# A change to a kernel

A Trainium2 kernel in Tile for eight cores. Each change is traced through the code before it is run; then its result is given, and at the end why.

## The inputs

From the reference program:

~~~python
kernel_name = 'mk_conv_seq_d1_conv_nhwc256_79adce'
def setup_float32(seed: int = 0):
    np.random.seed(seed)
    _w = jnp.asarray
    def _rec_inputs():
        import jax
        import jax.numpy as jnp
        _gk = jax.random.key(0)
        x = -0.0002928 + 1 * jax.random.normal(jax.random.fold_in(_gk, 1), (4, 64, 64, 256), jnp.float32)
        return x
    x = _rec_inputs()
    def _L0_conv_setup():
        import jax, jax.numpy as jnp
        import numpy as np
        key = jax.random.key(0)
        ks = jax.random.split(key, 8)
        B, W, H, C = (4, 64, 64, 256)
        C2 = C // 2
        s = 0.05
        x = jax.random.normal(ks[0], (B, W, H, C), dtype=jnp.float32)
        Wq = jax.random.normal(ks[1], (C, C2), dtype=jnp.float32) * s
        bq = jax.random.normal(ks[2], (C2,), dtype=jnp.float32) * s
        Wk = jax.random.normal(ks[3], (C, C2), dtype=jnp.float32) * s
        bk = jax.random.normal(ks[4], (C2,), dtype=jnp.float32) * s
        Wv = jax.random.normal(ks[5], (C, C), dtype=jnp.float32) * s
        bv = jax.random.normal(ks[6], (C,), dtype=jnp.float32) * s
        gamma = jnp.array([0.5], dtype=jnp.float32)
        return {'x': x, 'Wq': Wq, 'bq': bq, 'Wk': Wk, 'bk': bk, 'Wv': Wv, 'bv': bv, 'gamma': gamma}
    _L0_conv_all = _L0_conv_setup()
    _L0_conv_in = {k: v for k, v in _L0_conv_all.items() if k in ('Wq', 'bq', 'Wk', 'bk', 'Wv', 'bv', 'gamma', )}
    del _L0_conv_all
    return {
        "x": x,
        "L0_conv_Wq": _L0_conv_in["Wq"],
        "L0_conv_bq": _L0_conv_in["bq"],
        "L0_conv_Wk": _L0_conv_in["Wk"],
        "L0_conv_bk": _L0_conv_in["bk"],
        "L0_conv_Wv": _L0_conv_in["Wv"],
        "L0_conv_bv": _L0_conv_in["bv"],
        "L0_conv_gamma": _L0_conv_in["gamma"],
    }
def setup_inputs():
    return {k: jnp.asarray(v).astype(jnp.bfloat16) for k, v in setup_float32(0).items()}
~~~

## The kernel

This version passes the check below.

~~~python
from contextlib import ExitStack
from concourse import bass, masks, mybir
from concourse import replica_groups as RG
from concourse.libnrt import PhysicalAddress
F32 = mybir.dt.float32
I32 = mybir.dt.int32
BF16 = mybir.dt.bfloat16
ACTF = mybir.ActivationFunctionType
ALU = mybir.AluOpType
AX = mybir.AxisListType
ET = mybir.EngineType
CHUNKS = [(0, 512), (512, 512), (1024, 512), (1536, 256), (1792, 256)]
NP = 19
SUMLAG = 3
SPREAD = 3
S_MIN = 2.0**-80
S_MAX = 2.0**100
def input_shard_spec():
    return {"x": (("core_a", "core_b"), None, None, None)}
def _peer(arm, r):
    base = arm.logical - arm.logical % 8
    me = RG.logical_to_physical_core_id(arm.logical, arm.node_id_4)
    to = RG.logical_to_physical_core_id(base + r, arm.node_id_4)
    pa = PhysicalAddress.from_phys(to)
    mask = RG.get_dma_mask_from_physical(me, to)
    return dict(pid=pa.pnc, routing_id=arm.pa.rid, dma_engine_mask=mask)
def _n_engines(arm, src, dst):
    base = arm.logical - arm.logical % 8
    a = RG.logical_to_physical_core_id(base + src, arm.node_id_4)
    b = RG.logical_to_physical_core_id(base + dst, arm.node_id_4)
    return bin(RG.get_dma_mask_from_physical(a, b)).count("1")
def kernel(tc, ins, outs):
    nc = tc.nc
    x, out = ins["x"], outs[0]
    xf = x[:, :, :, :].flatten()
    nch = len(CHUNKS)
    h_v = nc.vector.partition_id() % 2
    slot_v = [h_v, 1 - h_v]
    h_a = nc.scalar.partition_id() % 2
    slot_a = [h_a, 1 - h_a]
    with (
        tc.sbuf_pool(name="const", bufs=1) as cp,
        tc.sbuf_pool(name="work", bufs=1) as wp,
        ExitStack() as main,
    ):
        ones = cp.tile([128, 512], BF16, name="ones")
        nc.vector.memset(ones[:], 1.0)
        one1 = cp.tile([1, 1], F32, name="one1")
        nc.vector.memset(one1[:], 1.0)
        ident = cp.tile([128, 128], BF16, name="ident")
        masks.make_identity(nc, ident[:])
        so = cp.tile([128, 2, 16, 128], BF16, name="so")
        xT = cp.tile([128, 2, 8, 2, 128], BF16, name="xT")
        xsrc = xf.rearrange("(c g k j e) -> c g k j e", c=128, g=2, k=2, j=8)
        xr = cp.tile([128, 2, 2, 1024], BF16, name="xr")
        xrsrc = xf.rearrange("(c g a k e) -> c g a k e", c=128, g=2, a=2, k=2)
        wqk = cp.tile([128, 2, 256], BF16, name="wqk")
        wv = cp.tile([128, 2, 256], BF16, name="wv")
        bqk = cp.tile([128, 256], BF16, name="bqk")
        bvt = cp.tile([128, 2], BF16, name="bvt")
        gam = cp.tile([128, 1], BF16, name="gam")
        bvf = cp.tile([128, 2], F32, name="bvf")
        gamf = cp.tile([128, 1], F32, name="gamf")
        tiny = cp.tile([128, 1], F32, name="tiny")
        nc.gpsimd.memset(tiny[:], 1e-35)
        sh = cp.tile([128, 1], F32, name="sh")
        tl = cp.tile([1, 1], F32, name="tl")
        for arm in tc.SwitchCoreId([ET.SP], n=128):
            k = arm.logical % 2
            for g in range(2):
                for j0 in range(0, 8, 4):
                    nc.sync.dma_start_transpose(
                        out=xT[:, g, j0 : j0 + 4].rearrange("p j k c -> p (j k) c"),
                        in_=xsrc[:, g, k, j0 : j0 + 4, :].rearrange("c j e -> c (j e)"),
                    )
        def load_w(dst, name):
            nc.scalar.dma_start(out=dst, in_=ins[name][:, :].rearrange("(k p) d -> p k d", p=128))
        load_w(wqk[:, :, 128:256], "L0_conv_Wk")
        nc.scalar.dma_start(out=bqk[:, 128:256], in_=ins["L0_conv_bk"][:].partition_broadcast(128))
        load_w(wqk[:, :, 0:128], "L0_conv_Wq")
        nc.scalar.dma_start(out=bqk[:, 0:128], in_=ins["L0_conv_bq"][:].partition_broadcast(128))
        load_w(wv[:], "L0_conv_Wv")
        nc.gpsimd.dma_start(
            out=bvt[:], in_=ins["L0_conv_bv"][:].rearrange("(k p) -> p k", p=128), allow_slow_non_contiguous=True
        )
        nc.gpsimd.dma_start(out=gam[:], in_=ins["L0_conv_gamma"][:].partition_broadcast(128))
        nc.scalar.activation(out=tl[:], in_=one1[:], func=ACTF.Exp)
        Q = cp.tile([128, 16, 128], BF16, name="Q")
        Ks = cp.tile([128, 128], BF16, name="Ks")
        Ko, Kr = [cp.tile([128, 2, 8, 128], BF16, name=f"K{o}") for o in "or"]
        Vo, Vr = [cp.tile([128, 2, 4, 2, 256], BF16, name=f"V{o}") for o in "or"]
        wl = CHUNKS[-1][1]
        units = [(ci, 0, 2, 0, CHUNKS[ci][1]) for ci in range(nch - 2)]
        units += [(nch - 2, g, 1, 0, CHUNKS[-2][1]) for g in range(2)]
        units += [(nch - 1, 0, 1, 0, wl), (nch - 1, 1, 1, 0, 128), (nch - 1, 1, 1, 128, 64), (nch - 1, 1, 1, 192, 64)]
        recv = [cp.tile([128, 8, gn, cw], BF16, name=f"recv{i}") for i, (_, _, gn, _, cw) in enumerate(units)]
        lim = cp.tile([128, 16], F32, name="lim")
        flag = cp.tile([128, 16], BF16, name="flag")
        fall = cp.tile([128, 8, 16], BF16, name="fall")
        fint = cp.tile([128, 1], I32, name="fint")
        def kt(rho):
            return (Kr if rho // 8 % 2 else Ko)[:, rho // 16, rho % 8, :]
        def vt(rho):
            return (Vr if rho // 16 else Vo)[:, rho // 8 % 2, rho % 8 // 2, rho % 2, :]
        Qf = Q[:].rearrange("c j d -> c (j d)")
        ov = ovs = out[:, :, :, :].rearrange("b w h c -> b (w h c)").rearrange(
            "b (c g a k n) -> c b k g a n", c=128, g=2, a=2, k=2
        )
        with tc.collective(
            replica_groups=[list(range(8))],
            shared_outs=[Kr[:], Vr[:], fall[:]] + [t[:] for t in recv],
            sems=3 + len(units),
        ) as cc, tc.manual_schedule(engines={ET.PE, ET.DVE, ET.Activation}):
            early_t, early_p = ExitStack(), ExitStack()
            tp = early_t.enter_context(tc.psum_pool(name="early_t", bufs=4))
            qp = early_p.enter_context(tc.psum_pool(name="early_p", bufs=4, side="right"))
            def ps_t(shape, dt=F32):
                return tp.tile(shape, dt, name="t", tag="t", bufs=4)
            def ps_p(shape, dt=F32):
                return qp.tile(shape, dt, name="q", tag="q", bufs=4)
            def ps_e(shape, dt=F32):
                return pe.tile(shape, dt, name="e", tag="e", bufs=2)
            def ps_a(shape, dt=F32):
                return pa.tile(shape, dt, name="a", tag="a", bufs=2)
            warm = ps_t([128, 512])
            for i in range(6):
                nc.tensor.matmul(warm[:], lhsT=ones[:, 0:128], rhs=ones[:], start=True, stop=True)
            bb = bqk[:].rearrange("c (a d) -> c a d", a=2)
            def proj(ps, g, js, c0, c1):
                for i, j in enumerate(js):
                    for k in range(2):
                        nc.tensor.matmul(
                            ps[:, i, :],
                            lhsT=xT[:, g, j, k, :],
                            rhs=wqk[:, k, c0:c1],
                            start=k == 0,
                            stop=k == 1,
                        )
            def kput(ps, g, j0, nj):
                nc.vector.tensor_tensor(
                    out=Ko[:, bass.ds(slot_v[g], 1), j0 : j0 + nj, :].rearrange("c o j d -> c (o j) d"),
                    in0=ps,
                    in1=bb[:, 1:2, :].to_broadcast([128, nj, 128]),
                    op=ALU.add,
                )
            def qput(ps, g, q):
                i0 = g * 8 + 4 * q
                nc.vector.tensor_tensor(
                    out=Q[:, i0 : i0 + 4, :], in0=ps, in1=bb[:, 0:1, :].to_broadcast([128, 4, 128]), op=ALU.add
                )
            def qproj(g, q):
                ps = ps_a([128, 4, 128])
                proj(ps, g, range(4 * q, 4 * q + 4), 0, 128)
                qput(ps[:], g, q)
            def vproj(jp, e, dve=False, alloc=ps_a):
                ps = alloc([128, 2, 256])
                for jj in range(2):
                    for k in range(2):
                        nc.tensor.matmul(
                            ps[:, jj, :],
                            lhsT=wv[:, k, e * 128 : (e + 1) * 128],
                            rhs=xT[:, :, 2 * jp + jj, k, :],
                            start=k == 0,
                            stop=k == 1,
                        )
                jl = 2 * jp % 4
                dst = Vo[:, bass.ds((slot_v if dve else slot_a)[jp // 2], 1), jl : jl + 2, e, :].rearrange(
                    "p o j c -> p (o j) c"
                )
                if dve:
                    nc.vector.tensor_scalar(
                        out=dst, in0=ps[:], scalar1=bvf[:, e : e + 1], scalar2=None, op0=ALU.add
                    )
                else:
                    nc.scalar.activation(out=dst, in_=ps[:], func=ACTF.Identity, bias=bvt[:, e : e + 1])
            def send_k():
                for arm in tc.SwitchCoreId([ET.Pool], n=128):
                    r = arm.logical % 8
                    for i in range(2):
                        cc.remote_dma(Kr[:, i], Ko[:, 1 - i], remote_sem=cc.sems[0], **_peer(arm, r ^ 1))
                    cc.wait_inc(cc.sems[0], 2 * _n_engines(arm, r ^ 1, r), acquire=[Kr[:]])
            def send_v():
                for arm in tc.SwitchCoreId([ET.Pool], n=128):
                    r = arm.logical % 8
                    for i in range(2):
                        cc.remote_dma(Vr[:, i], Vo[:, 1 - i], remote_sem=cc.sems[1], **_peer(arm, r ^ 1))
                    for a in range(2):
                        nc.gpsimd.dma_start(out=xr[:, :, a, :], in_=xrsrc[:, :, a, r % 2, :])
                    cc.wait_inc(cc.sems[1], 2 * _n_engines(arm, r ^ 1, r), acquire=[Vr[:]])
            mx = wp.tile([128, 1], BF16, name="mx")
            m1 = wp.tile([1, 1], BF16, name="m1")
            nshift = cp.tile([128, 1], F32, name="nshift")
            def kproj(g, q):
                ps = ps_p([128, 4, 128])
                proj(ps, g, range(4 * q, 4 * q + 4), 128, 256)
                kput(ps[:], g, 4 * q, 4)
                return ps
            psk = kproj(0, 0)
            psq = ps_p([128, 4, 128])
            proj(psq, 0, range(4), 0, 128)
            nc.vector.tensor_tensor(out=Ks[:], in0=psk[:, 0, :], in1=bb[:, 1, :], op=ALU.add)
            qput(psq[:], 0, 0)
            kproj(0, 1)
            psq = ps_p([128, 4, 128])
            proj(psq, 0, range(4, 8), 0, 128)
            pse = ps_t([128, 512])
            nc.tensor.matmul(pse[:], lhsT=Ks[:], rhs=Qf[:, 0:512], start=True, stop=True)
            nc.vector.reduce_max(out=mx[:], in_=pse[:], axis=AX.X)
            nc.vector.tensor_copy(out=bvf[:], in_=bvt[:])
            qput(psq[:], 0, 1)
            v00 = ps_p([128, 2, 256])
            psk = ps_p([128, 4, 128])
            proj(psk, 1, range(4), 128, 256)
            kput(psk[:], 1, 0, 4)
            vproj(0, 0, alloc=lambda shape: v00)
            vproj(0, 1, alloc=ps_t)
            psm = ps_t([1, 128], BF16)
            nc.tensor.transpose(out=psm[:], in_=mx[:], identity=ident[:])
            nc.vector.reduce_max(out=m1[:], in_=psm[:], axis=AX.X)
            psk = ps_p([128, 4, 128])
            proj(psk, 1, range(4, 8), 128, 256)
            kput(psk[:], 1, 4, 4)
            send_k()
            psb = ps_p([128, 1])
            vproj(1, 0, alloc=ps_p)
            nc.tensor.matmul(psb[:], lhsT=ones[0:1, 0:128], rhs=m1[:], start=True, stop=True)
            nc.vector.tensor_scalar(out=sh[:], in0=psb[:], scalar1=-2.0, scalar2=80.0, op0=ALU.mult, op1=ALU.add)
            nc.vector.tensor_scalar(out=nshift[:], in0=psb[:], scalar1=-1.0, scalar2=16.0, op0=ALU.mult, op1=ALU.add)
            nc.vector.tensor_tensor(out=nshift[:], in0=nshift[:], in1=sh[:], op=ALU.min)
            vproj(1, 1, True, alloc=ps_p)
            early_t.close()
            pe = main.enter_context(tc.psum_pool(name="pe", bufs=2))
            fill = [
                lambda: None,
                lambda: (vproj(2, 0, True), qproj(1, 0)),
                lambda: vproj(2, 1, True),
                lambda: vproj(3, 0, True),
                lambda: (vproj(3, 1, True), send_v()),
                lambda: qproj(1, 1),
                lambda: nc.vector.tensor_copy(out=gamf[:], in_=gam[:]),
            ]
            steps = []
            for ci, (n0, w) in enumerate(CHUNKS):
                T = 1024 // w
                for t in range(0, 32, T):
                    steps.append((ci, n0, w, T, t))
            P, acc, acs, pair, rinv = {}, {}, {}, {}, {}
            sfin = {}
            todo = []
            def emit_e(i):
                ci, n0, w, T, t = steps[i]
                ps = ps_e([128, T, w])
                for u in range(T):
                    nc.tensor.matmul(ps[:, u, :], lhsT=kt(t + u), rhs=Qf[:, n0 : n0 + w], start=True, stop=True)
                p = wp.tile([128, T, w], BF16, name="p", tag="p", bufs=NP)
                nc.scalar.activation(out=p[:], in_=ps[:], func=ACTF.Exp, bias=nshift[:, 0:1], scale=1.0)
                P[i] = p
                if t // T % 2:
                    todo.append((i + (4 if i < 12 else 0), i))
            def fold(cur, m, w, dt):
                while m > 1:
                    m //= 2
                    nxt = wp.tile([128, m, w], dt, name="part", tag=f"part{m}{dt}", bufs=1)
                    nc.vector.tensor_tensor(out=nxt[:], in0=cur[:, 0:m, :], in1=cur[:, m : 2 * m, :], op=ALU.add)
                    cur = nxt
                return cur
            def emit_adds(i):
                ci, n0, w, T, t = steps[i]
                j = t // T
                p = P[i]
                pr = wp.tile([128, T, w], BF16, name="pr", tag="pr", bufs=2)
                nc.vector.tensor_tensor(out=pr[:], in0=P[i - 1][:], in1=p[:], op=ALU.add)
                if j == 1:
                    pair[ci] = pr
                    return
                if j == 3:
                    acs[ci] = wp.tile([128, T, w], F32, name="acs", tag="acs", bufs=2)
                src = pair[ci] if j == 3 else acs[ci]
                if ci == nch - 1 and t + T >= 32 - 2 * T:
                    if t + T < 32:
                        nc.vector.tensor_tensor(out=acs[ci][:], in0=src[:], in1=pr[:], op=ALU.add)
                        early = fold(acs[ci], T, w, F32)
                        acs[ci] = early
                    else:
                        late = fold(pr, T, w, BF16)
                        sb = wp.tile([128, 1, w], BF16, name="fold", tag="fold1", bufs=2)
                        nc.vector.tensor_tensor(out=sb[:], in0=src[:], in1=late[:], op=ALU.add)
                        sfin[i + 4] = (ci, sb, w)
                    return
                nc.vector.tensor_tensor(out=acs[ci][:], in0=src[:], in1=pr[:], op=ALU.add)
                if t + T == 32:
                    cur, m = acs[ci], T
                    while m > 1:
                        m //= 2
                        nxt = wp.tile([128, m, w], BF16 if m == 1 else F32, name="fold", tag=f"fold{m}", bufs=2)
                        nc.vector.tensor_tensor(out=nxt[:], in0=cur[:, 0:m, :], in1=cur[:, m : 2 * m, :], op=ALU.add)
                        cur = nxt
                    sfin[i + (4 if ci < SPREAD else 3)] = (ci, cur, w)
            def emit_sum(ci, sb, w):
                ps = ps_e([128, 2, 512])
                nb, b0 = w // 128, CHUNKS[ci][0] // 128
                for b in range(nb):
                    nc.tensor.matmul(
                        ps[:, 1, b : b + 1], lhsT=sb[:, 0, b * 128 : (b + 1) * 128], rhs=ones[:, 0:1],
                        start=True, stop=True,
                    )
                r = wp.tile([128, w], F32, name="rinv", tag="rinv", bufs=2)
                rinv[ci] = r
                sums = lim[:, b0 : b0 + nb]
                if ci < SPREAD or ci == nch - 1:
                    nc.vector.tensor_scalar(out=sums, in0=ps[:, 1, 0:nb], scalar1=1e-35, scalar2=None, op0=ALU.add)
                else:
                    nc.scalar.activation(out=sums, in_=ps[:, 1, 0:nb], func=ACTF.Identity, bias=tiny[:, 0:1])
                col = wp.tile([128, nb], F32, name="col")
                nc.vector.reciprocal(out=col[:], in_=sums)
                if ci < SPREAD:
                    row = nc.dram_tensor(f"row{ci}", [w], F32)
                    nc.gpsimd.dma_start(
                        out=row[:].rearrange("(b p) -> p b", p=128), in_=col[:], allow_slow_non_contiguous=True
                    )
                    nc.gpsimd.dma_start(out=r[:], in_=row[:].partition_broadcast(128))
                    return
                hi = wp.tile([128, nb, 128], BF16, name="hi", tag="hi", bufs=2)
                lo = wp.tile([128, nb, 128], BF16, name="lo", tag="lo", bufs=2)
                for b in range(nb):
                    nc.vector.tensor_scalar(
                        out=hi[:, b, :], in0=ident[:], scalar1=col[:, b : b + 1], scalar2=None, op0=ALU.mult
                    )
                for b in range(nb):
                    nc.vector.scalar_tensor_tensor(
                        out=lo[:, b, :], in0=ident[:], scalar=col[:, b : b + 1], in1=hi[:, b, :],
                        op0=ALU.mult, op1=ALU.subtract,
                    )
                spread.append((i + 2, ci, hi, lo, r, w))
            spread = []
            def emit_spread():
                _, ci, hi, lo, r, w = spread.pop()
                ps = ps_e([128, 2, 512])
                nc.tensor.matmul(ps[:, 0, 0:w], lhsT=ones[:, 0:128], rhs=hi[:], start=True, stop=False)
                nc.tensor.matmul(ps[:, 0, 0:w], lhsT=ones[:, 0:128], rhs=lo[:], start=False, stop=True)
                nc.scalar.copy(out=r[:], in_=ps[:, 0, 0:w])
                if ci == nch - 1:
                    send_flag()
            def send_flag():
                ok = wp.tile([128, 2, 16], F32, name="ok")
                nc.vector.tensor_scalar(out=ok[:, 0, :], in0=lim[:], scalar1=S_MIN, scalar2=None, op0=ALU.is_ge)
                nc.vector.tensor_scalar(out=ok[:, 1, :], in0=lim[:], scalar1=S_MAX, scalar2=None, op0=ALU.is_le)
                okm = wp.tile([128, 1], F32, name="okm")
                nc.vector.tensor_reduce(out=okm[:], in_=ok[:], axis=AX.XY, op=ALU.min)
                nc.vector.tensor_scalar(
                    out=flag[:], in0=okm[:].to_broadcast([128, 16]), scalar1=0.5, scalar2=None, op0=ALU.is_lt
                )
                sem = cc.sems[2 + len(units)]
                cc.remote_dma_broadcast_einops(fall[:], flag[:], remote_sem=sem, repeat="R p f -> S p R f")
                cc.wait_inc(sem, 16, acquire=[fall[:]])
            def put_out(ui, ps, c0, w):
                ci, g0, gn, u0, _ = units[ui]
                n0 = CHUNKS[ci][0] + c0
                a0, nn = n0 // 1024, n0 % 1024
                o = wp.tile([128, gn, w], F32, name="o", tag="o", bufs=2)
                nc.vector.scalar_tensor_tensor(
                    out=o[:], in0=ps, scalar=gam[:, 0:1],
                    in1=rinv[ci][:, c0 : c0 + w].unsqueeze(1).to_broadcast([128, gn, w]),
                    op0=ALU.mult, op1=ALU.mult,
                )
                nc.vector.tensor_tensor(
                    out=recv[ui][:, 0, :, c0 - u0 : c0 - u0 + w], in0=o[:],
                    in1=xr[:, g0 : g0 + gn, a0, nn : nn + w], op=ALU.add,
                )
            def finish_unit(ui):
                ci, g0, gn, c0, w = units[ui]
                n0 = CHUNKS[ci][0] + c0
                rc = recv[ui]
                a0, nn = n0 // 1024, n0 % 1024
                put_out(ui, acc[ui][:, 0:gn, 0:w], c0, w)
                final = ui >= len(units) - 4
                for arm in tc.SwitchCoreId([ET.Pool, ET.SP] + ([ET.Activation] if final else []), n=128):
                    r = arm.logical % 8
                    if r != 0:
                        cc.remote_dma(rc[:, r], rc[:, 0], remote_sem=cc.sems[2 + ui], **_peer(arm, 0))
                    else:
                        cc.wait_inc(
                            cc.sems[2 + ui],
                            sum(_n_engines(arm, s, 0) for s in range(1, 8)),
                            acquire=[rc[:, 1:8]],
                        )
                        for g in range(gn):
                            for k in range(2):
                                eng = nc.scalar if final and k else nc.sync
                                eng.dma_start(
                                    out=ov[:, :, k, g0 + g, a0, nn : nn + w],
                                    in_=rc[:, :, g, :].rearrange("c (b k) n -> c b k n", k=2)[:, :, k, :],
                                )
            av = []
            for ui, (ci, g0, gn, c0, cw) in enumerate(units):
                av += [(i, ui, c0, cw) for i, s in enumerate(steps) if s[0] == ci]
            def emit_av(a):
                i, ui, c0, cw = av[a]
                ci, g0, gn, u0, uw = units[ui]
                T, t = steps[i][3], steps[i][4]
                if t == 0:
                    acc[ui] = ps_e([128, 2, 512]) if c0 else ps_a([128, 2, 512])
                for u in range(T):
                    for g in range(g0, g0 + gn):
                        nc.tensor.matmul(
                            acc[ui][:, g - g0, 0:cw],
                            lhsT=vt(t + u)[:, g * 128 : (g + 1) * 128],
                            rhs=P[i][:, u, c0 : c0 + cw],
                            start=(t + u == 0),
                            stop=(t + u == 31),
                        )
                if t + T == 32:
                    finish_unit(ui)
            n = len(steps)
            a = done = 0
            def advance(to):
                nonlocal a, done
                while a < len(av) and done < to:
                    done += units[av[a][1]][2] * av[a][3] / (2 * CHUNKS[units[av[a][1]][0]][1])
                    emit_av(a)
                    a += 1
            for i in range(n):
                emit_e(i)
                if i in sfin:
                    emit_sum(*sfin.pop(i))
                if i == 1:
                    early_p.close()
                    pa = main.enter_context(tc.psum_pool(name="pa", bufs=2, side="right"))
                if i < len(fill):
                    fill[i]()
                while todo and todo[0][0] <= i:
                    emit_adds(todo.pop(0)[1])
                lag = 5 if i < 12 else 6 if i < 22 else 7 if i < 32 else 8 if i < 42 else 9
                if spread and i >= spread[0][0]:
                    advance(i + 0.5 - lag)
                    emit_spread()
                advance(i + 1 - lag)
            advance(n - 9 + SUMLAG)
            emit_sum(*sfin.popitem()[1])
            advance(n - 4.5)
            emit_spread()
            advance(n)
            fm = wp.tile([128, 1], BF16, name="fm")
            nc.vector.tensor_reduce(out=fm[:], in_=fall[:], axis=AX.XY, op=ALU.max)
            psf = ps_e([1, 1])
            nc.tensor.matmul(psf[:], lhsT=fm[:], rhs=ones[:, 0:1], start=True, stop=True)
            nc.vector.tensor_scalar(out=fint[0:1, :], in0=psf[:], scalar1=0.5, scalar2=None, op0=ALU.is_gt)
        redo = nc.values_load(
            fint[0:1, 0:1], min_val=0, max_val=1, skip_runtime_bounds_check_because="a comparison's 0 or 1"
        )
        with tc.If(redo > 0):
            every = nc.dram_tensor("every", [8, 128, 2, 2048], BF16)
            xv = xr[:].rearrange("c g a (i d) -> c g (a i) d", d=128)
            with tc.For_i(0, 16, 1) as i:
                qd = wp.tile([128, 128], BF16, name="qd")
                nc.vector.tensor_copy(out=qd[:], in_=Q[:, bass.ds(i, 1), :].rearrange("c o d -> c (o d)"))
                mxs = wp.tile([128, 4], F32, name="mxs")
                sums = wp.tile([128, 4], F32, name="sums")
                nmax = wp.tile([128, 1], F32, name="nmax")
                tot = wp.tile([128, 1], F32, name="tot")
                pn = [wp.tile([128, 1024], BF16, name="p", tag="p", bufs=NP) for _ in range(4)]
                def energies(k):
                    ps = pe.tile([128, 2, 512], F32, name="e", tag="e", bufs=2)
                    for u in range(2):
                        kh = (Kr if k % 2 else Ko)[:, k // 2, 4 * u : 4 * u + 4, :].rearrange("c j d -> c (j d)")
                        nc.tensor.matmul(ps[:, u, :], lhsT=qd[:], rhs=kh, start=True, stop=True)
                    return ps
                for k in range(4):
                    nc.vector.tensor_reduce(out=mxs[:, k : k + 1], in_=energies(k)[:], axis=AX.XY, op=ALU.max)
                nc.vector.tensor_reduce(out=tot[:], in_=mxs[:], axis=AX.X, op=ALU.max)
                nc.vector.tensor_scalar(out=nmax[:], in0=tot[:], scalar1=-1.0, scalar2=None, op0=ALU.mult)
                for k in range(4):
                    nc.scalar.activation(
                        out=pn[k][:], in_=energies(k)[:].rearrange("p u m -> p (u m)"), func=ACTF.Exp,
                        bias=nmax[:, 0:1], scale=1.0, accum_out=sums[:, k : k + 1],
                    )
                rs = wp.tile([128, 1], F32, name="rs")
                nc.vector.tensor_reduce(out=tot[:], in_=sums[:], axis=AX.X, op=ALU.add)
                nc.vector.reciprocal(out=rs[:], in_=tot[:])
                for k in range(4):
                    nc.vector.tensor_scalar(
                        out=pn[k][:], in0=pn[k][:], scalar1=rs[:, 0:1], scalar2=None, op0=ALU.mult
                    )
                av = pa.tile([128, 2, 512], F32, name="a", tag="a", bufs=2)
                for k in range(4):
                    tp = pe.tile([128, 8, 128], BF16, name="e", tag="e", bufs=2)
                    for u in range(8):
                        nc.tensor.transpose(out=tp[:, u, :], in_=pn[k][:, u * 128 : (u + 1) * 128], identity=ident[:])
                    pt = wp.tile([128, 8, 128], BF16, name="p", tag="p", bufs=NP)
                    nc.scalar.copy(out=pt[:], in_=tp[:])
                    for u in range(8):
                        rho = 8 * k + u
                        for g in range(2):
                            nc.tensor.matmul(
                                av[:, g, 0:128],
                                lhsT=vt(rho)[:, g * 128 : (g + 1) * 128],
                                rhs=pt[:, u, :],
                                start=rho == 0,
                                stop=rho == 31,
                            )
                ag = wp.tile([128, 2, 128], F32, name="ag")
                nc.vector.tensor_scalar(
                    out=ag[:], in0=av[:, :, 0:128], scalar1=gamf[:, 0:1], scalar2=None, op0=ALU.mult
                )
                nc.vector.tensor_tensor(
                    out=so[:, :, bass.ds(i, 1), :].rearrange("c g o d -> c g (o d)"),
                    in0=ag[:],
                    in1=xv[:, :, bass.ds(i, 1), :].rearrange("c g o d -> c g (o d)"),
                    op=ALU.add,
                )
            sf = so.rearrange("c g i d -> c g (i d)")
            with tc.collective(replica_groups=[list(range(8))], shared_outs=[every[:]], sems=1) as c2:
                c2.remote_dma_broadcast_einops(
                    every[:], sf, remote_sem=c2.sems[0], repeat="R c g n -> S R c g n"
                )
                c2.wait_inc(c2.sems[0], 16, acquire=[every[:]])
            ea = every[:].rearrange("r c g (a n) -> r c g a n", a=2)
            for r in range(8):
                for g in range(2):
                    nc.gpsimd.dma_start(
                        out=ovs[:, r // 2, r % 2, g, :, :], in_=ea[r, :, g, :, :]
                    )
~~~

## The check

Each version is built for the chip and then run in the instruction-level simulator with its race detector on. The run must end, and the outputs must be finite and agree with the reference within bounds. A version can fail by a data race, a semaphore race, a deadlock, NaN or inf, wrong values, a read of memory that it has not written, or a refusal by the build. The simulator fills memory that was never written with NaN and refuses most reads of bytes that still belong to an earlier tile. Tile gives a tile its slot at its first write; tiles of one tag take their slots in the order in which the code first writes them, while other ready work may be reordered; a deadlock over slots is found when the kernel is built.

## Change 1, to the kernel above

~~~diff
--- before.py
+++ after.py
@@ -203,8 +203,8 @@
             kproj(0, 1)
             psq = ps_p([128, 4, 128])
             proj(psq, 0, range(4, 8), 0, 128)
-            pse = ps_t([128, 512])
-            nc.tensor.matmul(pse[:], lhsT=Ks[:], rhs=Qf[:, 0:512], start=True, stop=True)
+            pse = ps_t([128, 256])
+            nc.tensor.matmul(pse[:], lhsT=Ks[:], rhs=Qf[:, 0:256], start=True, stop=True)
             nc.vector.reduce_max(out=mx[:], in_=pse[:], axis=AX.X)
             nc.vector.tensor_copy(out=bvf[:], in_=bvt[:])
             qput(psq[:], 0, 1)
@@ -430,7 +430,7 @@
                     fill[i]()
                 while todo and todo[0][0] <= i:
                     emit_adds(todo.pop(0)[1])
-                lag = 5 if i < 12 else 6 if i < 22 else 7 if i < 32 else 8 if i < 42 else 9
+                lag = 5 if i < 12 else 6 if i < 22 else 7 if i < 32 else 8 if i < 42 else 9 if i < 58 else 8.5
                 if spread and i >= spread[0][0]:
                     advance(i + 0.5 - lag)
                     emit_spread()
~~~

### Trace

1. Hunk 1: `pse` (PSUM, tag "t") shrinks from [128, 512] to [128, 256], and its matmul reads `Qf[:, 0:256]` instead of `0:512`. `reduce_max` into `mx` follows. Hunk 2: for `i` in 58..63, `lag` becomes 8.5 instead of 9. This moves the calls `advance(i + 0.5 - lag)` and `advance(i + 1 - lag)`, hence where the AV matmuls, `finish_unit`, `put_out` and the remote sends stand relative to `emit_spread`.

2. Hunk 1, operands. Does every byte read have a writer? `Qf[:, 0:256]` is Q indices 0 and 1, written by `qput(psq[:], 0, 0)` before the matmul. `Ks` is written by the add from `psk[:, 0, :]`. The output is 256 fp32 = 1 KiB in one bank with `start=True`, and `reduce_max` reads exactly `pse[:]`. The Trainium skill's PSUM page clears bits over the whole bank for such a matmul; nothing else accumulates in this tile. Tag "t" already holds 2 KiB tiles such as `warm`, so the slot is unchanged.

3. Hunk 1, values. Is a smaller sample for the shift dangerous? Softmax is invariant to the shift. Weights of 0.05 over 256 channels give q and k near 0.8, so an energy has deviation near 0.64*sqrt(128) = 7.2. The maximum of 32768 samples instead of 65536 drops by a unit or so. `nshift` is min(16-m, 80-2m), so with m near 35 exponents stay far below the fp32 limit, and sums lie well inside `S_MIN`..`S_MAX`. Were they outside, `flag` would take the `tc.If(redo > 0)` path. This closes on values.

4. Hunk 2, step numbering. Chunks of 512 have T = 2 and 16 steps each: 0..47. Chunks of 256 have T = 4 and 8 steps each: chunk 3 is 48..55, chunk 4 is 56..63; `n` = 64. Units 0..2 add 1 to `done` per entry. Units 3 and 4 (gn 1, cw 256, chunk 256) add 256/512 = 0.5 per entry, 8 entries each. Unit 3 therefore finishes when `done` becomes 52.

5. Trips before the change point. At i = 57 the lag is 9, `advance(49)`: `done` = 49, two entries of unit 3 emitted (steps 48, 49). All increments are exact binary fractions.

6. When does chunk 3's reciprocal row come into being? Step 55 has `t // T` = 7, odd, so `todo` gets (55, 55) and `emit_adds(55)` runs at i = 55. There t+T = 32 and ci = 3 is not below `SPREAD`, so `sfin[58]` is set. At i = 58 `emit_sum` makes `r`, stores `rinv[ci] = r`, and appends `spread.append((i + 2, ...))` with 60. For ci = 3 nothing in `emit_sum` writes `r`; its only write is `nc.scalar.copy(out=r[:], in_=ps[:, 0, 0:w])` in `emit_spread`.

7. New trips. i = 58: `advance(50.5)`, five entries of unit 3 in all. i = 59: `advance(51.5)`, seven entries, `done` = 51.5. i = 60: `spread[0][0]` is 60, so the branch first runs `advance(60 + 0.5 - 8.5)` = `advance(52.0)`. As 51.5 < 52, the eighth entry (step 55) is emitted, t+T = 32, and `finish_unit(3)` runs here, before `emit_spread()`.

8. Was that so before? With lag 9, `done` at the end of i = 59 was 51. At i = 60 `advance(51.5)` emitted only the seventh entry, then came `emit_spread`, then `advance(52)` finished unit 3. The half step has swapped the order.

9. What does the swapped order read? `finish_unit(3)` calls `put_out`, whose DVE `scalar_tensor_tensor` takes `in1=rinv[ci][:, c0 : c0 + w]`. That tile object exists, so Python does not fail, but no instruction has written it. A tile gets its slot at its first write, and that copy is traced later. Dependencies follow the written order, so the copy is at best ordered after this read; no edge makes the read wait for it. Earlier contents in that slot would be chunk 1's row, another tile's data.

10. Remaining places. i = 61..63 give `advance` to 53.5, 54.5, 55.5: unit 4 only, up to step 54, whose P exists. After the loop `advance(58)` reaches step 59 of unit 5, `emit_sum` and `advance(59.5)` run, then `emit_spread`; unit 5 finishes at 60, after it. Chunk 4 is unharmed. P tiles are released no later than before.

11. Weighing: hunk 1 is harmless. Hunk 2 makes `put_out` for unit 3 read `rinv[3]` before its only write, on every schedule, since the emission order itself is wrong. The likeliest report is a read of a never-written tile; a build complaint or a scheduling deadlock over the unassigned slot is the lesser alternative.

Verdict before the run: it reads memory that it has not written, or goes out of bounds (chance of passing: 2 in 100).

### Result

The version read memory that it had not written, or went out of bounds.

~~~text
concourse.bass_interp.WorkerFailure: Worker process crashed during simulation: 1 (exit code 1), 2 (exit code 1), 3 (exit code 1), 4 (exit code 1), 5 (exit code 1), 6 (exit code 1), 7 (exit code 1), 8 (exit code 1)
Worker 1 raised RuntimeError: Attempt to read data for sbuf tensor rinv_3105 (id: 150) accessed memory that's potentially conflicting with
- rinv_2420 (line 307, id: 104)
(The other workers' errors are in this exception's `raised`, and on stderr.)
~~~

## Trying a fix

Steps 7 to 9 found this fault: `rinv_3105` is the row that `put_out` reads unwritten at i = 60, and `rinv_2420` (line 307) is likely chunk 1's row in that slot. Only the call before `emit_spread` must give back the half step.

~~~diff
--- before.py
+++ after.py
@@ -433,5 +433,5 @@
                 lag = 5 if i < 12 else 6 if i < 22 else 7 if i < 32 else 8 if i < 42 else 9 if i < 58 else 8.5
                 if spread and i >= spread[0][0]:
-                    advance(i + 0.5 - lag)
+                    advance(i - lag)
                     emit_spread()
                 advance(i + 1 - lag)
~~~

At i = 60 the first call is `advance(51.5)`, which emits nothing since `done` is already 51.5. `emit_spread` writes the row, then `advance(52.5)` finishes unit 3 and starts unit 4. No other chunk reaches this branch. The tags "e" and "a" keep their allocation order, and P tiles are read no later than in the passing version. The smaller maximum sample keeps exponents in range, so little risk remains. Chance of passing: 94 in 100.

The patched version passed the check.

The build and the run confirm that the patch cures the fault. The first call at i = 60 now asks for 51.5 and emits nothing, so at this trip it gives up the AV work placed before `emit_spread`. The lag of 8.5 and the smaller `pse` stay. Hunk 1 passed only together with the patched hunk 2. The patched version was not run on a chip. No printed line calls for another mend.

## Why change 1 failed

The deciding rule, from the check's text and the message, is that most reads of bytes that still belong to an earlier tile are refused, this one among them. Before the change, lag 9 stopped the call before `emit_spread` one entry short of finishing unit 3.

A chip would be harmed too (not run): by the code, the multiply has no written reciprocal to use, so chunk 3's g = 0 output would be scaled by whatever the slot holds.

The trace in hindsight. Steps 6 to 9 decided it and hold. Recounting gives `done` = 49, 50.5 and 51.5 at the end of i = 57 to 59 and 52 just before `emit_spread()` at i = 60; under lag 9 it gives 51 at the end of i = 59 and 51.5 just before `emit_spread()`, as written. The tail of step 10 also recounts.

The result settles step 11's doubt between a read of a never-written tile and a build complaint: the build went through, and the simulator refused the read of the unwritten row because its bytes conflict with an earlier tile's. It also bears out step 9's guess of an earlier row in the slot, though chunk 1 is only likely. Step 3 rested on an estimate of the energies. The patched version keeps the smaller `pse` and passes, which supports that closing in the simulator. No second fault was named.

To carry over. When a lag or threshold in an emission schedule changes, recount by hand the trip at which each consumer is emitted against the trip that emits the only write of its operand, including fractional half steps placed before that write.
